# A change to a kernel

A Trainium2 kernel in raw Bass. Each change is traced through the code before it is run; then its result is given, and at the end why.

## The inputs

From the reference program:

~~~python
kernel_name = 'mk_cond_resid_d2_seqx_r4_60f772'
~~~

The reference program's inputs, by name, type and shape:

~~~text
x: float32 [4, 512, 512]
cond_2048: float32 [4, 512]
L0_cond_W_emb: float32 [512, 1024]
L0_cond_b_emb: float32 [1024]
L0_cond_g_norm: float32 [512]
L0_cond_W_qkv: float32 [512, 1536]
L0_cond_g_q: float32 [32]
L0_cond_g_k: float32 [32]
L0_cond_W_out: float32 [512, 512]
L1_cond_W_ih: float32 [512, 1536]
L1_cond_W_hh: float32 [512, 1536]
L1_cond_b_ih: float32 [1536]
L1_cond_b_hh: float32 [1536]
~~~

## The kernel

This version passes the check below. Parts that the changes do not touch are left out, as marked.

~~~python
from contextlib import ExitStack
import concourse.bass as bass
from concourse import mybir
ALU = mybir.AluOpType
ACT = mybir.ActivationFunctionType
F32 = mybir.dt.float32
F32R = mybir.dt.float32r
AX_X = mybir.AxisListType.X
P = 128
B, T, D = 4, 512, 512
HEADS = 16
DH = D // HEADS
KT = D // P
TT = T // P
G = HEADS // 4
EPS = 1e-6
BLK = P // B
QD = 32
N_TILES = G * TT
N_QUADS = G * TT
LAG = 6
N_SLOTS = N_QUADS + LAG + 1
N_BLK = T // BLK
RING = 36
HIST = 16
ENTRY = 3 * 17
GCOL = 3 * P
LEAD = 6
ADD = 8
def attention_gru_kernel(nc, x, cond, W_emb, b_emb, g_norm, W_qkv, g_q, g_k, W_out,
                         W_ih, W_hh, b_ih, b_hh, out):
    with ExitStack() as ctx:
        def sb(name, shape):
            return ctx.enter_context(nc.sbuf_tensor(name, shape, F32))
        def sem(name):
            return ctx.enter_context(nc.semaphore(name))
        wqkv = sb("wqkv", [P, KT, 3 * D])
        whh = wqkv
        wout = sb("wout", [P, KT, D])
        wih = sb("wih", [P, KT, 3 * D])
        ident = sb("ident", [P, P])
        ident_r = ctx.enter_context(nc.sbuf_tensor("ident_r", [P, P], F32R))
        g_row = sb("g_row", [P, 2, 4, DH])
        condT = sb("condT", [P, KT, B])
        bembT = sb("bembT", [P, 2 * KT])
        gnT = sb("gnT", [P, KT])
        mod_all = sb("mod_all", [P, B, 2 * KT])
        mod_b = sb("mod_b", [P, 2 * KT])
        b_in = sb("b_in", [P, GCOL])
        b_hid = sb("b_hid", [P, GCOL])
        x1T = sb("x1T", [P, KT, B, T])
        wemb = x1T[:].rearrange("p k b t -> p (k b t)")[:, 0:KT * 2 * D].rearrange("p (k n) -> p k n", k=KT)
        xb = sb("xb", [P, TT, D])
        xr = sb("xr", [P, TT, D])
        xT = sb("xT", [P, KT, T])
        ssq = sb("ssq", [P, TT])
# ... lines 57 to 74 left out
        hist_flat = xb_flat[:, D:D + HIST * ENTRY]
        gate_cols = lambda ap, g, j: ap.rearrange("p (g c j x) -> p g c j x", c=KT, j=4, x=QD)[:, g, :, j, :]
        rT = sb("rT", [P, P])
        znT = sb("znT", [P, 2, P])
        r_pair = sb("r_pair", [P, 16, 2])
        v_pair = sb("v_pair", [P, 16, 2])
        t_z = sb("t_z", [P, 2, 8])
        z_trip = sb("z_trip", [P, 16, 3])
        with ExitStack() as attention_only:
            stacks = attention_only.enter_context(nc.sbuf_tensor("stacks", [P, 2, 2, 4, T], F32R))
            probs = attention_only.enter_context(nc.sbuf_tensor("probs", [P, 4, T], F32))
            probsT = attention_only.enter_context(nc.sbuf_tensor("probsT", [P, 4, TT, P], F32))
            v_sb = attention_only.enter_context(nc.sbuf_tensor("v_sb", [P, G, TT, P], F32))
            xnT = attention_only.enter_context(nc.sbuf_tensor("xnT", [P, KT, T], F32))
            split = attention_only.enter_context(nc.sbuf_tensor("split", [P, 2, 4, 4, DH], F32R))
            sq = attention_only.enter_context(nc.sbuf_tensor("sq", [P, 2, 2 * P], F32))
            embT = sq[:, 0, :]
        seeds = sb("seeds", [P, RING, GCOL])
        gi_image = sb("gi_image", [P, 2 * B, GCOL])
        gi_spill = nc.dram_tensor("gi_spill", (P, 2 * B, GCOL), F32, kind="Internal").ap()
        ps = ctx.enter_context(nc.psum_tensor("ps", [P, 8, 512], F32))
        SC, PO, PJ, PM = (0, 1, 2, 3), 4, (5, 6), 7
        pj = lambda n: SC[n] if n < 4 else PJ[n % 2]
        X_BANKS = (PO, PJ[0], PJ[1], PM)
        GI_BANKS, ROW_BANK = (6, 7), 7
        (ld_cond, ld_emb, ld_wqkv, ld_wout, ld_wih, ld_whh, ld_bias, ld_gi, ld_x, ld_g, st_gi, st_out) = (
            sem(n) for n in ("ld_cond", "ld_emb", "ld_wqkv", "ld_wout", "ld_wih", "ld_whh", "ld_bias", "ld_gi",
                             "ld_x", "ld_g", "st_gi", "st_out"))
        s = {n: sem(n) for n in (
            "ident_zero", "ident_ready", "identr_ready", "emb_done", "bemb1", "gn_ready", "pm_zero", "embT_done", "mod_ready", "gk_ready",
            "ssq_done", "rstd_done", "modb_ready", "xr_ready", "xn_ps", "xnT_dve", "xnT_act", "x_ps",
            "xT_ready", "out_sent", "pool_waited",
            "proj_done", "sq_done", "ss_done", "recip_done", "half_ready", "norm_done", "high_done", "split_ready", "ms_done", "qkms_done", "qkrs_done", "qn_done", "tq_done", "tk_done", "qT_ready", "kT_ready",
            "s_done", "max_done", "exp_done", "pt_done", "ptev_dve", "ptev_act",
            "rexp_done", "rtr_done", "r_ready", "pv_done", "oT_ready", "ox_ready", "y_done", "x1_ready",
            "bias_ready", "image_clear", "seeds_clear", "hid_n_ready", "pairs_ready", "banks_open", "gi_done", "gi_evac", "seeded", "h_a", "h_b",
            "r_sum", "zna_sum", "znb_sum", "rT_ready", "znaT_ready", "znbT_ready", "tr_done", "r_ready_gru", "va_done", "vb_done",
            "tza_done", "tzb_done", "za_done", "zb_done", "na_done", "nb_done", "out_added", "rows_ps", "rows_ready")}
        def step_banks(step):
            first = 3 * (step % 2)
            return first, first + 1, first + 2
        def seed_parts(block_no):
            first, parts, done = block_no * BLK % RING, [], 0
            while done < BLK:
                count = min(BLK - done, RING - (first + done) % RING)
                parts.append(((first + done) % RING, done, count))
                done += count
            return parts
        def gi_landed(block_no):
            return 16 * sum(4 * len(seed_parts(n)) for n in range(block_no + 1))
        def elements(step, half):
            first = step % HIST * ENTRY + 3 + 24 * half
            return hist_flat[:, first:first + 24]
        def next_elements(step, half):
            first = (step + 1) % HIST * ENTRY + 3 + 24 * half - 1
            return hist_flat[:, first:first + 24]
        block = ctx.enter_context(nc.Block())
        @block.sync
        def _(sp):
            nat = lambda w: w.rearrange("(k p) n -> p k n", p=P)
            sp.dma_start(xb[:], x[0].rearrange("(t p) f -> p t f", p=P)).then_inc(ld_x, 16)
            sp.dma_start(wemb, nat(W_emb)).then_inc(ld_emb, 16)
            sp.wait_ge(ld_emb, 16)
            sp.dma_start(wqkv[:], nat(W_qkv)).then_inc(ld_wqkv, 16)
            for b in range(B):
                sp.wait_ge(s["xT_ready"], (b * KT + KT))
                if b < B - 1:
                    sp.dma_start(xb[:], x[b + 1].rearrange("(t p) f -> p t f", p=P)).then_inc(ld_x, 16)
            def send_gi(n):
                sp.wait_ge(s["gi_evac"], 3 * B * (n + 1))
                if n > 0:
                    sp.wait_ge(ld_gi, gi_landed(n - 1))
                sp.dma_start(gi_spill, gi_image[:]).then_inc(st_gi, 16)
                sp.wait_ge(st_gi, 16 * (n + 1))
                if n > 0:
                    sp.wait_ge(s["seeded"], (n + 1) * BLK - RING)
                for first, done, count in seed_parts(n):
                    for j in range(4):
                        sp.dma_start(seeds[QD * j:QD * j + 2 * B, first:first + count, :],
                                     gi_spill[QD * j + done:QD * j + done + count].rearrange("t r n -> r t n")
                                     ).then_inc(ld_gi, 16)
            def send_rows(m):
                sp.wait_ge(s["rows_ready"], KT * (m + 1))
                for b in range(B):
                    sp.dma_start(out[b, m * BLK:m * BLK + BLK, :], out_rows[BLK * b:BLK * b + BLK, :]).then_inc(st_out, 16)
            sp.wait_ge(s["seeds_clear"], 2)
            send_gi(0)
            for m in range(N_BLK):
                if m + 1 < N_BLK:
                    send_gi(m + 1)
                if m > 0:
                    send_rows(m - 1)
            send_rows(N_BLK - 1)
            sp.wait_ge(st_out, 16 * B * N_BLK)
        @block.gpsimd
        def _(pool):
            def await_on_pool(semaphore, value):
                pool.wait_ge(semaphore, value)
                pool.sem_inc(s["pool_waited"], 1)
# ... lines 174 to 178 left out
            def rms_of_rows(batch):
                await_on_pool(s["ssq_done"], (batch + 1))
                nc.gpsimd.tensor_scalar(ms[:], ssq[:], D * EPS, None, ALU.add).then_inc(s["ms_done"], 1)
                await_on_pool(s["ms_done"], (batch + 1))
                nc.gpsimd.tensor_tensor(rstd[:], ms[:], half_neg[:, 0:TT], ALU.pow).then_inc(s["rstd_done"], 1)
            await_on_pool(s["half_ready"], 1)
            rms_of_rows(0)
            pool.dma_start(wout[:], W_out.rearrange("(k p) n -> p k n", p=P)).then_inc(ld_wout, 16)
            pool.dma_start(wih[:], W_ih.rearrange("(k p) n -> p k n", p=P)).then_inc(ld_wih, 16)
            for j in range(4):
                quarter = slice(QD * j, QD * j + QD)
                for tile, source in ((b_in, b_ih), (b_hid, b_hh)):
                    pool.dma_start(tile[quarter, :].rearrange("p (n x) -> p n x", x=QD),
                                   source.rearrange("(n j x) -> j n x", j=4, x=QD)[j].partition_broadcast(QD)
                                   ).then_inc(ld_bias, 16)
            await_on_pool(s["gk_ready"], 1)
            for b in range(B):
# ... lines 196 to 209 left out
                nc.gpsimd.tensor_tensor(xT[:].rearrange("p k t -> p (k t)"), xT[:].rearrange("p k t -> p (k t)"),
                                        oT[:].rearrange("p k t -> p (k t)"), ALU.add).then_inc(s["ox_ready"], 1)
            nc.gpsimd.memset(seeds[:, RING // 2:RING, :], 0.0).then_inc(s["seeds_clear"], 1)
            await_on_pool(s["proj_done"], B * N_TILES)
            pool.dma_start(whh[:], W_hh.rearrange("(k p) n -> p k n", p=P)).then_inc(ld_whh, 16)
        @block.tensor
        def _(pe):
            def transpose(dst, src):
                return nc.tensor.transpose(dst, src, ident[:])
            pe.wait_ge(ld_cond, 16 * (KT + 2))
            pe.wait_ge(ld_emb, 16)
            pe.wait_ge(s["pm_zero"], 1)
            for k in range(KT):
                for j in range(4):
                    last = nc.tensor.matmul(ps[QD * j:QD * j + B, PM, 0:2 * P], condT[:, k, :],
                                            wemb[:, k, :].rearrange("p (c j x) -> p c j x", c=2 * KT, j=4)[:, :, j, :],
                                            start=(k == 0), stop=(k == KT - 1), tile_position=(0, QD * j))
            last.then_inc(s["emb_done"], 1)
            pe.wait_ge(s["ident_ready"], 1)
            pe.wait_ge(s["identr_ready"], 1)
            pe.wait_ge(s["mod_ready"], 1)
            for b in range(B):
# ... lines 232 to 238 left out
                for c in range(KT):
                    for t in range(TT):
                        last = transpose(ps[:, X_BANKS[c], P * t:P * t + P], xb[:, t, P * c:P * c + P])
                    last.then_inc(s["x_ps"], 1)
                pe.wait_ge(ld_wqkv, 16)
                def transpose_stack(qk, i, bank):
                    for hh in range(4):
                        last = nc.tensor.transpose(ps[:, bank, P * hh:P * hh + P].bitcast(F32R),
                                                   split[:, qk, hh].rearrange("p c d -> p (c d)"), ident_r[:])
                    last.then_inc(s[("tq_done", "tk_done")[qk]], 1)
                for slot in range(N_SLOTS):
                    n, i, m = slot, slot - 2, slot - LAG
                    def transpose_rexp():
                        pe.wait_ge(s["rexp_done"], (b * N_QUADS + m))
                        transpose(ps[:, PJ[slot % 2], 3 * P:4 * P], rexp[:]).then_inc(s["rtr_done"], 1)
                    def project(k):
                        g, t = divmod(n, TT)
                        return nc.tensor.matmul(ps[:, pj(n), 0:3 * P], xnT[:, k, P * t:P * t + P],
                                                wqkv[:, k, :].rearrange("p (a g n) -> p a g n", a=3, g=G)[:, :, g, :],
                                                start=(k == 0), stop=(k == KT - 1))
                    def transpose_q():
                        pe.wait_ge(s["kT_ready"], (b * N_TILES + i))
                        pe.wait_ge(s["split_ready"], (b * N_TILES + (i + 1)))
                        transpose_stack(0, i, PM)
                    if slot > LAG and i < N_TILES:
                        transpose_q()
                    if 0 <= m - 1 and (i < N_TILES or m == N_QUADS):
                        transpose_rexp()
                    if 0 <= m < N_QUADS:
                        g, q = divmod(m, TT)
                        if q == 0:
                            pe.wait_ge(s["kT_ready"], (b * N_TILES + (TT * g + TT)))
                        for hh in range(4):
# ... lines 272 to 277 left out
                            nc.tensor.matmul(ps[:, SC[hh], :], stacks[:, g % 2, 0, hh, P * q:P * q + P], stacks[:, g % 2, 1, hh, :],
                                             start=True, stop=True).then_inc(s["s_done"], 1)
                            if hh == 0 and i >= N_TILES:
                                transpose_rexp()
                    if slot == LAG:
                        transpose_q()
                    if 0 <= m - 1 < N_QUADS:
                        g, q = divmod(m - 1, TT)
                        if q == 0:
                            pe.wait_ge(s["oT_ready"], (b * G + (g + 1)))
                        pe.wait_ge(s["ptev_dve"], (b * (2 * N_QUADS) + 2 * m))
                        pe.wait_ge(s["ptev_act"], (b * (2 * N_QUADS) + 2 * m))
                        for kc in range(TT):
                            for hh in range(4):
                                last = nc.tensor.matmul(
                                    ps[QD * hh:QD * hh + QD, PO, P * q:P * q + P],
                                    v_sb[:, g, kc, QD * hh:QD * hh + QD], probsT[:, hh, kc, :],
                                    start=(kc == 0), stop=(kc == TT - 1), tile_position=(0, QD * hh))
                        last.then_inc(s["pv_done"], 1)
                    if slot >= LAG and i < N_TILES:
                        pe.wait_ge(s["qT_ready"], (b * N_TILES + (i + 1)))
                        transpose_stack(1, i, PM)
# ... lines 300 to 311 left out
                    for hh in range(4):
                        if 0 <= m < N_QUADS:
# ... lines 314 to 316 left out
                            last.then_inc(s["pt_done"], 1)
                        if n < N_TILES and hh == 1:
                            project(1)
                    if n < N_TILES:
                        project(2)
                        project(3).then_inc(s["proj_done"], 1)
                    if slot < LAG and 0 <= i:
                        if i == 0:
                            pe.wait_ge(s["xT_ready"], (b * KT + KT))
# ... lines 326 to 329 left out
                        transpose_stack(1, i, PO)
                pe.wait_ge(ld_wout, 16)
                pe.wait_ge(s["oT_ready"], (b * G + (G + 1)))
                for c in range(KT):
                    for k in range(KT):
                        last = nc.tensor.matmul(ps[:, SC[c], :], wout[:, k, P * c:P * c + P], oT[:, k, :],
                                                start=(k == 0), stop=(k == KT - 1))
                    last.then_inc(s["y_done"], 1)
            pe.wait_ge(ld_wih, 16)
            pe.wait_ge(ld_whh, 16)
            def gi_piece(k, gates, b, block_no, bank):
                first, width = (0, 2 * P) if gates == GATES_RZ else (2 * P, P)
                for j in range(4):
                    last = nc.tensor.matmul(ps[QD * j:QD * j + QD, bank, first:first + width],
                                            x1T[:, k, b, BLK * block_no:BLK * block_no + BLK],
                                            gate_cols(wih[:, k, :], gates, j), start=(k == 0), stop=(k == KT - 1),
                                            tile_position=(0, QD * j))
                return last
            GATES_RZ, GATE_N = slice(0, 2), 2
            PIECES = [[(k, GATES_RZ)] for k in range(KT)] + [[(0, GATE_N), (1, GATE_N)], [(2, GATE_N), (3, GATE_N)]]
            def hidden_side(bank, gates, chunks, step, half):
                for k in (2 * half, 2 * half + 1):
                    first = step % HIST * ENTRY + 3 * (1 + B * k) + 1
                    for j in range(4):
                        weights = whh[:, k, :].rearrange("p (g c j x) -> p g c j x", c=KT, j=4, x=QD)[:, gates, chunks, j, :]
                        last = nc.tensor.matmul(ps[QD * j:QD * j + B, bank, 0:P],
                                                hist_flat[:, first:first + 3 * B - 2:3], weights,
                                                start=False, stop=False, skip_group_check=True, tile_position=(0, QD * j))
                return last
            R_GATE, ZN_GATES = 0, slice(1, 3)
            ALL_CHUNKS, CHUNKS_A, CHUNKS_B = slice(0, 4), slice(0, 2), slice(2, 4)
            pe.wait_ge(s["x1_ready"], (B + 1) * KT)
            for bank in range(6):
                for j in range(4):
                    last = nc.tensor.matmul(ps[QD * j:QD * j + B, bank, 0:P], ident[:, 0:B], ident[:],
                                            start=True, stop=True, tile_position=(0, QD * j))
            last.then_inc(s["banks_open"], 1)
            for n, b in ((0, 0), (0, 1), (0, 2), (0, 3), (1, 0)):
                if B * n + b >= 2:
                    pe.wait_ge(s["gi_evac"], 3 * (B * n + b - 1))
                for piece in PIECES:
                    for k, gates in piece:
                        last = gi_piece(k, gates, b, n, GI_BANKS[b % 2])
                last.then_inc(s["gi_done"], 1)
            def rows_of_block(m, c):
                for b in range(B):
                    last = nc.tensor.matmul(ps[BLK * b:BLK * b + BLK, ROW_BANK, P * c:P * c + P],
                                            x1T[:, c, b, BLK * m:BLK * m + BLK], ident[:], start=True, stop=True,
                                            tile_position=(0, BLK * b))
                return last
            for step in range(T):
                m, u = divmod(step, BLK)
                r_bank, zna_bank, znb_bank = step_banks(step)
                pe.wait_ge(s["h_a"], step + 1)
                pe.wait_ge(s["seeded"], step + 1)
                hidden_side(r_bank, R_GATE, ALL_CHUNKS, step, 0)
                hidden_side(zna_bank, ZN_GATES, CHUNKS_A, step, 0)
                pe.wait_ge(s["h_b"], step + 1)
                hidden_side(r_bank, R_GATE, ALL_CHUNKS, step, 1).then_inc(s["r_sum"], 1)
                hidden_side(zna_bank, ZN_GATES, CHUNKS_A, step, 1).then_inc(s["zna_sum"], 1)
                hidden_side(znb_bank, ZN_GATES, CHUNKS_B, step, 0)
                hidden_side(znb_bank, ZN_GATES, CHUNKS_B, step, 1).then_inc(s["znb_sum"], 1)
                ahead, q = divmod(step + LEAD, BLK)
                n = ahead + 1
                if n < N_BLK and q < 6 * B and step + LEAD >= 6:
                    b, i = divmod(q, 6)
                    if i == 0:
                        pe.wait_ge(s["gi_evac"], 3 * (B * n + b - 1))
                        if b == 1 and n >= 3:
                            pe.wait_ge(s["rows_ready"], KT * (n - 2))
                    for k, gates in PIECES[i]:
                        last = gi_piece(k, gates, b, n, GI_BANKS[b % 2])
                    if i == 5:
                        last.then_inc(s["gi_done"], 1)
                if m > 0 and 21 <= u < 21 + KT:
                    if u == 21:
                        pe.wait_ge(s["out_added"], BLK // ADD * m)
                        if m + 1 == N_BLK:
                            pe.wait_ge(s["rows_ready"], KT * (m - 1))
                        else:
                            pe.wait_ge(s["gi_evac"], 3 * B * (m + 2))
                    rows_of_block(m - 1, u - 21).then_inc(s["rows_ps"], 1)
            pe.wait_ge(s["out_added"], T // ADD)
            pe.wait_ge(s["rows_ready"], KT * (N_BLK - 1))
            for c in range(KT):
                rows_of_block(N_BLK - 1, c).then_inc(s["rows_ps"], 1)
        @block.scalar
        def _(act):
            for k in range(KT):
                act.dma_start(condT[:, k, :], cond[:, P * k:P * k + P].rearrange("b p -> p b"),
                             allow_slow_non_contiguous=True).then_inc(ld_cond, 16)
            act.dma_start(bembT[:], b_emb.rearrange("(k p) -> p k", p=P), allow_slow_non_contiguous=True).then_inc(ld_cond, 16)
            act.dma_start(gnT[:], g_norm.rearrange("(k p) -> p k", p=P), allow_slow_non_contiguous=True).then_inc(ld_cond, 16)
            for hh in range(4):
                act.dma_start(g_row[:, 0, hh, :], g_q.partition_broadcast(P)).then_inc(ld_g, 16)
                act.dma_start(g_row[:, 1, hh, :], g_k.partition_broadcast(P)).then_inc(ld_g, 16)
            def sum_squares():
                for t in range(TT):
                    last = nc.scalar.activation(xr[:, t, :], xb[:, t, :], ACT.Square, accum_out=ssq[:, t:t + 1])
                last.then_inc(s["ssq_done"], 1)
            act.wait_ge(ld_x, 16)
            sum_squares()
            act.wait_ge(ld_g, 128)
            nc.scalar.mul(g_row[:, 1], g_row[:, 1], DH ** 0.5).then_inc(s["gk_ready"], 1)
            for b in range(B):
# ... lines 435 to 444 left out
                for slot in range(N_SLOTS):
                    j, i, m = slot - 1, slot - 2, slot - LAG
                    if 0 <= j < N_TILES:
                        g, t = divmod(j, TT)
                        act.wait_ge(s["proj_done"], (b * N_TILES + (j + 1)))
                        nc.scalar.activation(v_sb[:, g, t, :], ps[:, pj(j), 2 * P:3 * P], ACT.Copy)
# ... lines 451 to 453 left out
                    def evacuate_stack(qk, i, bank):
                        g, t = divmod(i, TT)
                        act.wait_ge(s[("tq_done", "tk_done")[qk]], (b * N_TILES + (i + 1)))
                        nc.scalar.activation(stacks[:, g % 2, qk, :, P * t:P * t + P],
                                             ps[:, bank, :].rearrange("p (h t) -> p h t", h=4),
                                             ACT.Copy).then_inc(s[("qT_ready", "kT_ready")[qk]], 1)
                    if 3 <= slot <= LAG:
                        evacuate_stack(0, slot - 3, PM)
                        evacuate_stack(1, slot - 3, PO)
                    if slot >= LAG and i < N_TILES:
                        evacuate_stack(0, i, PM)
                    if 0 <= m - 1 < N_QUADS:
                        g, q = divmod(m - 1, TT)
                        act.wait_ge(s["rtr_done"], (b * N_QUADS + m))
                        nc.scalar.activation(rT_sb[:, g % 2, P * q:P * q + P], ps[:, PJ[slot % 2], 3 * P:4 * P],
                                             ACT.Copy).then_inc(s["r_ready"], 1)
                    if 0 <= m < N_QUADS:
                        for hh in range(4):
                            if hh == 2 and i < N_TILES:
                                evacuate_stack(1, i, PM)
                            act.wait_ge(s["max_done"], (b * (4 * N_QUADS) + (4 * m + hh + 1)))
                            nc.scalar.activation(probs[:, hh, :], ps[:, SC[hh], :], ACT.Exp,
                                                 bias=negmax[:, m % 2, hh:hh + 1],
                                                 accum_out=sums[:, m % 2, hh:hh + 1]).then_inc(s["exp_done"], 1)
                        for hh in (2, 3):
                            act.wait_ge(s["pt_done"], (b * (4 * N_QUADS) + (4 * m + hh + 1)))
                            nc.scalar.activation(probsT[:, hh, :, :].rearrange("p k q -> p (k q)"), ps[:, SC[hh], :],
                                                 ACT.Copy).then_inc(s["ptev_act"], 1)
                if b < B - 1:
                    act.wait_ge(ld_x, (b * 16 + 32))
                    sum_squares()
            def seed(step):
                nc.scalar.activation(ps[:, 3 * (step % 2):3 * (step % 2) + 3, 0:P],
                                     seeds[:, step % RING, :].rearrange("p (u n) -> p u n", u=3),
                                     ACT.Copy).then_inc(s["seeded"], 1)
            def copy_rows(c):
                nc.scalar.activation(out_rows[:, P * c:P * c + P], ps[:, ROW_BANK, P * c:P * c + P],
                                     ACT.Copy).then_inc(s["rows_ready"], 1)
            act.wait_ge(s["banks_open"], 1)
            act.wait_ge(s["pairs_ready"], 1)
            act.wait_ge(ld_gi, gi_landed(0))
            seed(0)
            seed(1)
            for step in range(T):
                m, u = divmod(step, BLK)
                act.wait_ge(s["rT_ready"], step + 1)
                nc.scalar.activation(r_pair[:, :, 1].rearrange("p (c b) -> p c b", b=B), rT[:].rearrange("p (c r) -> p c r", r=QD)[:, :, 0:B],
                                     ACT.Tanh, scale=0.5).then_inc(s["tr_done"], 1)
                act.wait_ge(s["tr_done"], step + 1)
                nc.scalar.activation(r_pair[:, :, 1], r_pair[:, :, 1], ACT.Copy, bias=0.5,
                                     scale=0.5).then_inc(s["r_ready_gru"], 1)
                for half, names in ((0, ("znaT_ready", "tza_done", "va_done", "na_done")),
                                    (1, ("znbT_ready", "tzb_done", "vb_done", "nb_done"))):
                    transposed, tz_name, v_name, n_name = names
                    act.wait_ge(s[transposed], step + 1)
                    nc.scalar.activation(t_z[:, half, :], znT[:, half, 0:16:2], ACT.Tanh, scale=0.5).then_inc(s[tz_name], 1)
                    act.wait_ge(s[v_name], step + 1)
                    nc.scalar.activation(elements(step, half).rearrange("p (e s) -> p e s", s=3)[:, :, 0:3:2],
                                         v_pair[:, 8 * half:8 * half + 8, 1].unsqueeze(2).broadcast_to([P, 8, 2]),
                                         ACT.Tanh).then_inc(s[n_name], 1)
                if step + 2 < T:
                    if (step + 2) % BLK == 0:
                        act.wait_ge(ld_gi, gi_landed((step + 2) // BLK))
                    seed(step + 2)
                if m > 0 and 26 <= u < 26 + KT:
                    c = u - 26
                    if c == 0:
                        act.wait_ge(st_out, 16 * B * (m - 1))
                    act.wait_ge(s["rows_ps"], KT * (m - 1) + KT)
                    copy_rows(c)
            act.wait_ge(st_out, 16 * B * (N_BLK - 1))
            for c in range(KT):
                act.wait_ge(s["rows_ps"], KT * N_BLK)
                copy_rows(c)
        @block.vector
        def _(dve):
            prime = (("x1_ready", KT), ("oT_ready", 1))
            for name, count in prime:
                dve.sem_inc(s[name], count)
            def over_rms(batch):
                dve.wait_ge(s["rstd_done"], (batch + 1))
                for t in range(TT):
                    nc.vector.tensor_scalar(xr[:, t, :], xb[:, t, :], rstd[:, t:t + 1], None, ALU.mult).then_inc(s["xr_ready"], 1)
            nc.vector.memset(ps[:, PM, :], 0.0).then_inc(s["pm_zero"], 1)
            dve.wait_ge(s["ident_ready"], 1)
            nc.vector.tensor_copy(ident_r[:], ident[:]).then_inc(s["identr_ready"], 1)
            dve.wait_ge(ld_cond, 16 * (KT + 2))
            nc.vector.tensor_scalar_add(bembT[:, 0:KT], bembT[:, 0:KT], 1.0).then_inc(s["bemb1"], 1)
            nc.vector.tensor_scalar_mul(gnT[:], gnT[:], D ** 0.5).then_inc(s["gn_ready"], 1)
# ... lines 543 to 548 left out
            for c in range(KT):
                nc.vector.tensor_scalar(mod_all[:, :, c], embT[:, QD * c:QD * c + B], bembT[:, c:c + 1], gnT[:, c:c + 1],
                                        ALU.add, ALU.mult)
                last = nc.vector.tensor_scalar(mod_all[:, :, KT + c], embT[:, QD * (KT + c):QD * (KT + c) + B],
                                               bembT[:, KT + c:KT + c + 1], None, ALU.add)
            last.then_inc(s["mod_ready"], 1)
            dve.wait_ge(s["mod_ready"], 1)
            for b in range(B):
# ... lines 557 to 579 left out
                for slot in range(N_SLOTS):
# ... lines 581 to 587 left out
                    if 0 <= m < N_QUADS:
# ... lines 589 to 597 left out
                        nc.vector.reciprocal(recip[:], sums[:, m % 2, :]).then_inc(s["recip_done"], 1)
                    if LAG <= slot and j < N_TILES:
                        over_qk_rms(j)
                    if 0 <= m < N_QUADS:
# ... lines 602 to 604 left out
                        nc.vector.tensor_copy(rexp[:].rearrange("p (h d) -> p h d", d=DH),
                                              recip[:].unsqueeze(2).broadcast_to([P, 4, DH])).then_inc(s["rexp_done"], 1)
                    if 0 <= m - 1 < N_QUADS and (m - 1) % TT == TT - 1:
                        dve.wait_ge(s["pv_done"], (b * N_QUADS + m))
                        dve.wait_ge(s["r_ready"], (b * N_QUADS + m))
# ... lines 610 to 612 left out
                else:
                    nc.vector.memset(seeds[:, 0:RING // 2, :], 0.0).then_inc(s["seeds_clear"], 1)
                dve.wait_ge(s["ox_ready"], (b + 1))
                for c in range(KT):
                    dve.wait_ge(s["y_done"], (b * KT + (c + 1)))
                    nc.vector.tensor_tensor(x1T[:, c, bass.ds(b, 1), :], ps[:, SC[c]:SC[c] + 1, :], xT[:, c:c + 1, :],
                                            ALU.add).then_inc(s["x1_ready"], 1)
            dve.wait_ge(ld_bias, 16 * 8)
            nc.vector.tensor_tensor(b_in[:, 0:2 * P], b_in[:, 0:2 * P], b_hid[:, 0:2 * P], ALU.add).then_inc(s["bias_ready"], 1)
            halves = lambda ap: ap.rearrange("p (h n) -> p h n", h=2)
# ... lines 623 to 635 left out
            dve.sem_inc(s["h_b"], 1)
            def evacuate_gi(b, part, bank):
                psum = ps[:, bank, P * part:P * part + P]
                bias = b_in[:, P * part:P * part + P]
                if part == 0:
                    op = nc.vector.tensor_tensor(gi_image[:, b, 0:P], psum, bias, ALU.add)
                else:
                    op = nc.vector.tensor_tensor(gate_of_row((b, B + b)[part - 1], part - 1), halves(psum), halves(bias), ALU.add)
                op.then_inc(s["gi_evac"], 1)
            def add_out(first):
                at = first % HIST
                entries = (at + 1) % HIST
                x1_part = x1T[:].rearrange("p c b t -> p (c b) t")[:, :, first:first + ADD]
                if entries + ADD <= HIST:
                    pieces = ((0, ADD, entries),)
                else:
                    pieces = ((0, HIST - entries, entries), (HIST - entries, ADD, 0))
                for lo, hi, entry in pieces:
                    h_part = hist[:, entry:entry + hi - lo, 1:17, 1].rearrange("p t e -> p e t")
                    last = nc.vector.tensor_tensor(x1_part[:, :, lo:hi], x1_part[:, :, lo:hi], h_part, ALU.add)
                last.then_inc(s["out_added"], 1)
            for b in range(B):
                dve.wait_ge(s["gi_done"], b + 1)
                for part in range(3):
                    evacuate_gi(b, part, GI_BANKS[b % 2])
            for step in range(T):
                m, u = divmod(step, BLK)
                r_bank, zna_bank, znb_bank = step_banks(step)
                def transpose_zn(half, bank):
                    return nc.vector.transpose(
                        znT[:, half, :].rearrange("p (r k b s) -> p k r s b", r=4, k=4, b=B, s=2), ps[:, bank, 0:P])
                def candidate(half):
                    first = 16 * half
                    return nc.vector.tensor_tensor_scan(
                        v_pair[:].rearrange("p e s -> p (e s)")[:, first:first + 16],
                        r_pair[:].rearrange("p e s -> p (e s)")[:, first:first + 16],
                        znT[:, half, 16:32], 0.0, ALU.mult, ALU.add)
                def z_gate(half):
                    return nc.vector.tensor_scalar(z_trip[:, 8 * half:8 * half + 8, 2], t_z[:, half, :], 0.5, 0.5,
                                                   ALU.mult, ALU.add)
                def new_state(half):
                    return nc.vector.tensor_tensor_scan(
                        next_elements(step, half), z_trip[:].rearrange("p e s -> p (e s)")[:, 24 * half:24 * half + 24],
                        elements(step, half), 0.0, ALU.mult, ALU.add)
# ... lines 680 to 683 left out
                dve.wait_ge(s["r_ready_gru"], step + 1)
                dve.wait_ge(s["znaT_ready"], step + 1)
                candidate(0).then_inc(s["va_done"], 1)
                dve.wait_ge(s["tza_done"], step + 1)
                z_gate(0).then_inc(s["za_done"], 1)
                dve.wait_ge(s["na_done"], step + 1)
                dve.wait_ge(s["za_done"], step + 1)
                new_state(0).then_inc(s["h_a"], 1)
                dve.wait_ge(s["znb_sum"], step + 1)
                transpose_zn(1, znb_bank).then_inc(s["znbT_ready"], 1)
                dve.wait_ge(s["znbT_ready"], step + 1)
                candidate(1).then_inc(s["vb_done"], 1)
                dve.wait_ge(s["tzb_done"], step + 1)
                z_gate(1).then_inc(s["zb_done"], 1)
                dve.wait_ge(s["nb_done"], step + 1)
                dve.wait_ge(s["zb_done"], step + 1)
                new_state(1).then_inc(s["h_b"], 1)
                if m + 1 < N_BLK:
                    b, part = divmod(u, 6)
                    if b < B and part < 3:
                        if part == 0:
                            dve.wait_ge(s["gi_done"], B * (m + 1) + b + 1)
                            if b == 0:
                                dve.wait_ge(st_gi, 16 * (m + 1))
                        evacuate_gi(b, part, GI_BANKS[b % 2])
                if step % ADD == 1 and step > ADD:
                    dve.wait_ge(s["h_a"], step)
                    dve.wait_ge(s["h_b"], step)
                    add_out(step - 1 - ADD)
            dve.wait_ge(s["h_a"], T + 1)
            dve.wait_ge(s["h_b"], T + 1)
            add_out(T - ADD)
_INS = ["x", "cond_2048", "L0_cond_W_emb", "L0_cond_b_emb", "L0_cond_g_norm", "L0_cond_W_qkv", "L0_cond_g_q",
        "L0_cond_g_k", "L0_cond_W_out", "L1_cond_W_ih", "L1_cond_W_hh", "L1_cond_b_ih", "L1_cond_b_hh"]
def kernel(**inputs):
    import numpy as _np
    import concourse.bacc as _bacc
    from concourse import mybir as _mybir
    from concourse.bass_utils import run_bass_kernel_spmd as _run
    nc = _bacc.Bacc("TRN2", target_bir_lowering=False, num_devices=1)
    arrays, args = {}, []
    for name in _INS:
        a = _np.ascontiguousarray(inputs[name])
        arrays[f"in_{name}"] = a
        args.append(nc.dram_tensor(f"in_{name}", a.shape, _mybir.dt.from_np(a.dtype), kind="ExternalInput").ap())
    args.append(nc.dram_tensor("out_0", (B, T, D), F32, kind="ExternalOutput").ap())
    attention_gru_kernel(nc, *args)
    r = _run(nc, [arrays], core_ids=[0])
    return r.results[0]["out_0"]
~~~

## The check

Each version is built for the chip and then run in the instruction-level simulator with its race detector on. The run must end, and the outputs must be finite and agree with the reference within bounds. A version can fail by a data race, a semaphore race, a deadlock, NaN or inf, wrong values, a read of memory that it has not written, or a refusal by the build. The simulator fills memory that was never written with NaN and refuses most reads of bytes that still belong to an earlier tile. The race detector takes semaphore waits and drains, with what follows from them, as order. Queue order serves between TensorE's matmuls and transposes, except in the row-tile case below; on another engine it does not order a compute instruction's write after an earlier compute instruction's read, whatever the distance. It also counts as data races, when nothing orders them, two engines on one PSUM bank and 32-partition quadrant, reads included; two matmuls from different row tiles of one tiling mode into one bank and quadrant; and two Pool instructions in which different Q7 cores both read or both write the same 16 partitions, the cores being counted from each operand's start partition. A wait on an engine's compute instruction covers its earlier compute instructions. Most reads of SBUF or PSUM bytes last written under another tensor's name are refused, padding included.

## Change 1, to the kernel above

~~~diff
--- before.py
+++ after.py
@@ -21,11 +21,12 @@
 LAG = 6
 N_SLOTS = N_QUADS + LAG + 1
 N_BLK = T // BLK
-RING = 36
+RING = 44
 HIST = 16
 ENTRY = 3 * 17
 GCOL = 3 * P
-LEAD = 6
+LEAD = 12
+WAVE = BLK // 2
 ADD = 8
 def attention_gru_kernel(nc, x, cond, W_emb, b_emb, g_norm, W_qkv, g_q, g_k, W_out,
                          W_ih, W_hh, b_ih, b_hh, out):
@@ -36,7 +37,6 @@
             return ctx.enter_context(nc.semaphore(name))
         wqkv = sb("wqkv", [P, KT, 3 * D])
         whh = wqkv
-        wout = sb("wout", [P, KT, D])
         wih = sb("wih", [P, KT, 3 * D])
         ident = sb("ident", [P, P])
         ident_r = ctx.enter_context(nc.sbuf_tensor("ident_r", [P, P], F32R))
@@ -89,6 +89,7 @@
             split = attention_only.enter_context(nc.sbuf_tensor("split", [P, 2, 4, 4, DH], F32R))
             sq = attention_only.enter_context(nc.sbuf_tensor("sq", [P, 2, 2 * P], F32))
             embT = sq[:, 0, :]
+            wout = attention_only.enter_context(nc.sbuf_tensor("wout", [P, KT, D], F32))
         seeds = sb("seeds", [P, RING, GCOL])
         gi_image = sb("gi_image", [P, 2 * B, GCOL])
         gi_spill = nc.dram_tensor("gi_spill", (P, 2 * B, GCOL), F32, kind="Internal").ap()
@@ -97,8 +98,8 @@
         pj = lambda n: SC[n] if n < 4 else PJ[n % 2]
         X_BANKS = (PO, PJ[0], PJ[1], PM)
         GI_BANKS, ROW_BANK = (6, 7), 7
-        (ld_cond, ld_emb, ld_wqkv, ld_wout, ld_wih, ld_whh, ld_bias, ld_gi, ld_x, ld_g, st_gi, st_out) = (
-            sem(n) for n in ("ld_cond", "ld_emb", "ld_wqkv", "ld_wout", "ld_wih", "ld_whh", "ld_bias", "ld_gi",
+        (ld_cond, ld_emb, ld_wqkv, ld_wout, ld_wih, ld_whh, ld_bias, ld_gi_early, ld_gi_late, ld_x, ld_g, st_gi, st_out) = (
+            sem(n) for n in ("ld_cond", "ld_emb", "ld_wqkv", "ld_wout", "ld_wih", "ld_whh", "ld_bias", "ld_gi_early", "ld_gi_late",
                              "ld_x", "ld_g", "st_gi", "st_out"))
         s = {n: sem(n) for n in (
             "ident_zero", "ident_ready", "identr_ready", "emb_done", "bemb1", "gn_ready", "pm_zero", "embT_done", "mod_ready", "gk_ready",
@@ -113,15 +114,14 @@
         def step_banks(step):
             first = 3 * (step % 2)
             return first, first + 1, first + 2
-        def seed_parts(block_no):
-            first, parts, done = block_no * BLK % RING, [], 0
-            while done < BLK:
-                count = min(BLK - done, RING - (first + done) % RING)
-                parts.append(((first + done) % RING, done, count))
-                done += count
-            return parts
-        def gi_landed(block_no):
-            return 16 * sum(4 * len(seed_parts(n)) for n in range(block_no + 1))
+        def seed_parts(wave):
+            first = wave * WAVE % RING
+            count = min(WAVE, RING - first)
+            done = wave % 2 * WAVE
+            return [part for part in ((first, done, count), (0, done + count, WAVE - count)) if part[2] > 0]
+        ld_gi = (ld_gi_early, ld_gi_late)
+        def gi_landed(wave):
+            return 16 * sum(4 * len(seed_parts(w)) for w in range(wave % 2, wave + 1, 2))
         def elements(step, half):
             first = step % HIST * ENTRY + 3 + 24 * half
             return hist_flat[:, first:first + 24]
@@ -143,16 +143,18 @@
             def send_gi(n):
                 sp.wait_ge(s["gi_evac"], 3 * B * (n + 1))
                 if n > 0:
-                    sp.wait_ge(ld_gi, gi_landed(n - 1))
+                    sp.wait_ge(ld_gi_early, gi_landed(2 * n - 2))
+                    sp.wait_ge(ld_gi_late, gi_landed(2 * n - 1))
                 sp.dma_start(gi_spill, gi_image[:]).then_inc(st_gi, 16)
                 sp.wait_ge(st_gi, 16 * (n + 1))
-                if n > 0:
-                    sp.wait_ge(s["seeded"], (n + 1) * BLK - RING)
-                for first, done, count in seed_parts(n):
-                    for j in range(4):
-                        sp.dma_start(seeds[QD * j:QD * j + 2 * B, first:first + count, :],
-                                     gi_spill[QD * j + done:QD * j + done + count].rearrange("t r n -> r t n")
-                                     ).then_inc(ld_gi, 16)
+                for wave in (2 * n, 2 * n + 1):
+                    if n > 0:
+                        sp.wait_ge(s["seeded"], (wave + 1) * WAVE - RING)
+                    for first, done, count in seed_parts(wave):
+                        for j in range(4):
+                            sp.dma_start(seeds[QD * j:QD * j + 2 * B, first:first + count, :],
+                                         gi_spill[QD * j + done:QD * j + done + count].rearrange("t r n -> r t n")
+                                         ).then_inc(ld_gi[wave % 2], 16)
             def send_rows(m):
                 sp.wait_ge(s["rows_ready"], KT * (m + 1))
                 for b in range(B):
@@ -364,7 +366,7 @@
                     last = nc.tensor.matmul(ps[QD * j:QD * j + B, bank, 0:P], ident[:, 0:B], ident[:],
                                             start=True, stop=True, tile_position=(0, QD * j))
             last.then_inc(s["banks_open"], 1)
-            for n, b in ((0, 0), (0, 1), (0, 2), (0, 3), (1, 0)):
+            for n, b in ((0, 0), (0, 1), (0, 2), (0, 3), (1, 0), (1, 1)):
                 if B * n + b >= 2:
                     pe.wait_ge(s["gi_evac"], 3 * (B * n + b - 1))
                 for piece in PIECES:
@@ -391,7 +393,7 @@
                 hidden_side(znb_bank, ZN_GATES, CHUNKS_B, step, 1).then_inc(s["znb_sum"], 1)
                 ahead, q = divmod(step + LEAD, BLK)
                 n = ahead + 1
-                if n < N_BLK and q < 6 * B and step + LEAD >= 6:
+                if n < N_BLK and q < 6 * B and step + LEAD >= 12:
                     b, i = divmod(q, 6)
                     if i == 0:
                         pe.wait_ge(s["gi_evac"], 3 * (B * n + b - 1))
@@ -401,14 +403,14 @@
                         last = gi_piece(k, gates, b, n, GI_BANKS[b % 2])
                     if i == 5:
                         last.then_inc(s["gi_done"], 1)
-                if m > 0 and 21 <= u < 21 + KT:
-                    if u == 21:
+                if m > 0 and 15 <= u < 15 + KT:
+                    if u == 15:
                         pe.wait_ge(s["out_added"], BLK // ADD * m)
                         if m + 1 == N_BLK:
                             pe.wait_ge(s["rows_ready"], KT * (m - 1))
                         else:
                             pe.wait_ge(s["gi_evac"], 3 * B * (m + 2))
-                    rows_of_block(m - 1, u - 21).then_inc(s["rows_ps"], 1)
+                    rows_of_block(m - 1, u - 15).then_inc(s["rows_ps"], 1)
             pe.wait_ge(s["out_added"], T // ADD)
             pe.wait_ge(s["rows_ready"], KT * (N_BLK - 1))
             for c in range(KT):
@@ -491,7 +493,7 @@
                                      ACT.Copy).then_inc(s["rows_ready"], 1)
             act.wait_ge(s["banks_open"], 1)
             act.wait_ge(s["pairs_ready"], 1)
-            act.wait_ge(ld_gi, gi_landed(0))
+            act.wait_ge(ld_gi_early, gi_landed(0))
             seed(0)
             seed(1)
             for step in range(T):
@@ -512,11 +514,11 @@
                                          v_pair[:, 8 * half:8 * half + 8, 1].unsqueeze(2).broadcast_to([P, 8, 2]),
                                          ACT.Tanh).then_inc(s[n_name], 1)
                 if step + 2 < T:
-                    if (step + 2) % BLK == 0:
-                        act.wait_ge(ld_gi, gi_landed((step + 2) // BLK))
+                    if (step + 2) % WAVE == 0:
+                        act.wait_ge(ld_gi[(step + 2) // WAVE % 2], gi_landed((step + 2) // WAVE))
                     seed(step + 2)
-                if m > 0 and 26 <= u < 26 + KT:
-                    c = u - 26
+                if m > 0 and 20 <= u < 20 + KT:
+                    c = u - 20
                     if c == 0:
                         act.wait_ge(st_out, 16 * B * (m - 1))
                     act.wait_ge(s["rows_ps"], KT * (m - 1) + KT)
@@ -654,8 +656,10 @@
                     h_part = hist[:, entry:entry + hi - lo, 1:17, 1].rearrange("p t e -> p e t")
                     last = nc.vector.tensor_tensor(x1_part[:, :, lo:hi], x1_part[:, :, lo:hi], h_part, ALU.add)
                 last.then_inc(s["out_added"], 1)
-            for b in range(B):
-                dve.wait_ge(s["gi_done"], b + 1)
+            for n, b in ((0, 0), (0, 1), (0, 2), (0, 3), (1, 0)):
+                dve.wait_ge(s["gi_done"], B * n + b + 1)
+                if n == 1:
+                    dve.wait_ge(st_gi, 16)
                 for part in range(3):
                     evacuate_gi(b, part, GI_BANKS[b % 2])
             for step in range(T):
@@ -698,14 +702,15 @@
                 dve.wait_ge(s["nb_done"], step + 1)
                 dve.wait_ge(s["zb_done"], step + 1)
                 new_state(1).then_inc(s["h_b"], 1)
-                if m + 1 < N_BLK:
-                    b, part = divmod(u, 6)
-                    if b < B and part < 3:
-                        if part == 0:
-                            dve.wait_ge(s["gi_done"], B * (m + 1) + b + 1)
-                            if b == 0:
-                                dve.wait_ge(st_gi, 16 * (m + 1))
-                        evacuate_gi(b, part, GI_BANKS[b % 2])
+                ahead, q = divmod(step + LEAD - 6, BLK)
+                b, part = divmod(q, 6)
+                n = ahead + 1
+                if n < N_BLK and b < B and part < 3 and step + LEAD - 6 >= 6:
+                    if part == 0:
+                        dve.wait_ge(s["gi_done"], B * n + b + 1)
+                        if b == 0:
+                            dve.wait_ge(st_gi, 16 * n)
+                    evacuate_gi(b, part, GI_BANKS[b % 2])
                 if step % ADD == 1 and step > ADD:
                     dve.wait_ge(s["h_a"], step)
                     dve.wait_ge(s["h_b"], step)
~~~

### Trace

1. Hunks in order.
 - Constants: `RING` 36→44, `LEAD` 6→12, new `WAVE` = 16.
 - `wout` leaves the permanent tensors and becomes the last tensor of `attention_only`.
 - `ld_gi` splits into `ld_gi_early` and `ld_gi_late`.
 - `seed_parts` and `gi_landed` now count 16-step waves.
 - `send_gi` waits on both semaphores and sends two waves per block.
 - PE: prologue gains gi piece (1,1); the guard becomes 12; rows move from u=21 to u=15 (bank 7).
 - ACT: first wait is early, seed waits come every 16 steps, row copies move to u=20.
 - DVE: prologue evacuates (1,0) with a `st_gi` wait; in-loop evacuation uses `step + LEAD - 6`.

2. Space and overlap, bytes per partition from the start of `attention_only`: stacks 0–32768, probs –40960, probsT –49152, v_sb –57344, xnT –65536, split –69632, sq –71680, wout –79872. After the inner stack closes: seeds 44·1536 = 67584, so 0–67584; gi_image 12288, so 67584–79872. Both ends meet at 79872. Before, wout's 8192 plus 71680 was also 79872, so the peak does not grow.

3. Does clearing seeds destroy `wout` while the last y projection still reads it? DVE memsets seeds before its `y_done` waits, and Pool memsets the rest just after `ox_ready`. Seeds ends at 67584 and wout starts at 71680, so neither memset touches wout. What overlaps wout is gi_image 71680–79872.

4. Who first writes gi_image, and when? In the printed lines, `evacuate_gi` on DVE, in program order after `dve.wait_ge(s["y_done"], (b * KT + (c + 1)))` for b=3, c=3, which is 16. That wait covers every PE read of wout. The clearing write that `image_clear` names is not printed (kernel, partly left out); the printed DVE stretch before the evacuations, after the y waits, has the omitted lines. The printed Pool tail clears only seeds. The split tail and sq, also under gi_image, are used before the last transposes, hence before those y matmuls.

5. The seeds halves moved. DVE clears slots 0–21, bytes 0–33792: stacks plus 1024 bytes of probs, which is new. Do probs readers precede it? The last slot has m−1 = 15, so DVE waits `pv_done` ≥ b·16+16; the probs transposes precede that matmul on PE, and a wait on an engine's compute instruction covers its earlier compute instructions. ACT's writes reach PE before the transposes. Ordered.

6. Pool clears 33792–67584, newly all of xnT and 2048 bytes of split. Its preceding add reads all of oT, whose last part DVE forms after that same `pv_done`. PE's projections and split transposes come earlier still, and the writers of those tensors were awaited by PE. The Pool wait on oT itself is in left-out lines, but the unchanged add needs it, and the old Pool memset already covered probsT, which the last PV reads. The two memsets meet at slot 22 and do not overlap.

7. Wave arithmetic. Wave 0: (0,0,16). Wave 1: (16,16,16). Wave 2: first 32, count 12, parts (32,0,12) and (0,12,4). Wave 3: first 48%44=4, (4,16,16). Wave 31: first 496%44=12, (12,16,16). Source rows `QD * j + done` stay inside 0–31 of quarter j. Overwrite guards: wave 2 waits seeded 4 and reuses slots 0–3; wave 3 waits 20 and reuses 4–19; wave 31 waits 468 and reuses steps 452–467. Each is exact.

8. Can a wait on a landed count be met by the wrong increments? `gi_landed(2)` = 16·(4+8) = 192 on early. Waves 2n and 2n+1 may be in flight together, but on different semaphores. Wave w+2 is issued only after `send_gi` has waited for both previous waves in full. The Trainium skill's DMA page says two DMAs in flight sharing a semaphore make partial counts meaningless; here every wait is for a complete same-parity total, so the split answers it.

9. Prologue by hand. PE (1,0) waits gi_evac 9, bank 6 after (0,2). PE (1,1) waits 12, bank 7 after (0,3). DVE evacuates the four of block 0 to 12, then waits gi_done 5 and `st_gi` 16. SP's `send_gi(0)` needs gi_evac 12 and seeds_clear 2, both available without DVE's next step. No cycle; gi_evac reaches 15. The store has finished reading gi_image before (1,0) overwrites it.

10. In-loop gi. PE step 0: 12 → n=1, b=2, i=0, waits 15: met. Step 6: b=3 waits 18; DVE step 0 has 6 → b=1, gi_done 6, evacuates at steps 0–2, reaching 18. DVE evacuates (1,2) at 6–8 (gi_done 7 from PE step 5) and (1,3) at 12–14 (gi_done 8 from PE step 11). PE step 20 starts (2,0), waits 21, set at DVE step 8. DVE step 26 waits gi_done 9 (PE step 25) and `st_gi` 32; `send_gi(1)` stores after gi_evac 24 at step 14. No piece is skipped or repeated: prologue PE ends at (1,1), DVE at (1,0). Last: n=15, b=3 on PE at 454–459, DVE 460–462, total 192.

11. Bank 7 for rows. Block m: (m+1,3) is evacuated at u=12–14; PE rows at u=15 wait `3 * B * (m + 2)`, for m=1 36, reached by DVE step 46, before PE step 47 needs anything later. `out_added` 4m comes at step 32m+1. ACT copies at u=20–23 after rows_ps counts all four; PE finished them at u=18. Next odd gi is b=1 at u=26, n=m+2, waiting rows_ready 4m, set by ACT u=23. At m=15, step 495 waits rows_ready 56, set by copies in block 14. Bank 7 therefore has one user at a time, which the PSUM page's collision rule requires.

12. Deadlock through SP? In iteration m−1, `send_gi(m)` last waits seeded 32m−12, reached at ACT step 32m−14, u=18 of block m−1. Then `send_rows(m-2)` needs the copies at u=20–23 of that block. ACT at u=20 of block m waits `st_out` for those rows, already sent. Example: m=2, ACT step 84 waits 64; SP issues rows 0 after ACT step 55. DVE step 90 waits `st_gi` 64; `send_gi(3)` stores after gi_evac 48 at step 78. The new seed waits (step 14 for wave 1, step 30 for wave 2, step 494 for wave 31) depend only on earlier seeds. No cycle.

13. x1T: does `add_out` overwrite columns still to be read by the earlier-moved gi? Block 1 is first altered at step 41; DVE waited gi_done 8 by step 12. The lead only widened. Rows read block m−1 after `out_added` 4m.

14. Weighing: no fault found in printed lines. Names used in lines 57–74 are unseen; a mention of `wout` there could break the build, but nothing printed shows one. The riskiest new overlap is gi_image over wout, closed by DVE's last `y_done` wait. The forecast is that it passes.

Verdict before the run: it passes the check (chance of passing: 87 in 100).

### Result

The version passed the check. It also gave the right result on a Trainium2 chip.

## Why change 1 passed

A near version failed with a semaphore race:

~~~text
SemaphoreRace: Activation (I-35479) waits for semaphore $107 ld_gi >= 64, which can be met by SP (I-67) (incremented it to 16), SP (I-68) (incremented it to 32), SP (I-69) (incremented it to 48), SP (I-70) (incremented it to 64) and also by SP (I-71) (incremented it to 80), SP (I-72) (incremented it to 96), SP (I-73) (incremented it to 112), SP (I-74) (incremented it to 128): on hardware the wait may pass after either.
~~~

From that version to this one:

~~~diff
--- before.py
+++ after.py
@@ -99,6 +99,6 @@
         X_BANKS = (PO, PJ[0], PJ[1], PM)
         GI_BANKS, ROW_BANK = (6, 7), 7
-        (ld_cond, ld_emb, ld_wqkv, ld_wout, ld_wih, ld_whh, ld_bias, ld_gi, ld_x, ld_g, st_gi, st_out) = (
-            sem(n) for n in ("ld_cond", "ld_emb", "ld_wqkv", "ld_wout", "ld_wih", "ld_whh", "ld_bias", "ld_gi",
+        (ld_cond, ld_emb, ld_wqkv, ld_wout, ld_wih, ld_whh, ld_bias, ld_gi_early, ld_gi_late, ld_x, ld_g, st_gi, st_out) = (
+            sem(n) for n in ("ld_cond", "ld_emb", "ld_wqkv", "ld_wout", "ld_wih", "ld_whh", "ld_bias", "ld_gi_early", "ld_gi_late",
                              "ld_x", "ld_g", "st_gi", "st_out"))
         s = {n: sem(n) for n in (
@@ -120,6 +120,7 @@
             done = wave % 2 * WAVE
             return [part for part in ((first, done, count), (0, done + count, WAVE - count)) if part[2] > 0]
+        ld_gi = (ld_gi_early, ld_gi_late)
         def gi_landed(wave):
-            return 16 * sum(4 * len(seed_parts(w)) for w in range(wave + 1))
+            return 16 * sum(4 * len(seed_parts(w)) for w in range(wave % 2, wave + 1, 2))
         def elements(step, half):
             first = step % HIST * ENTRY + 3 + 24 * half
@@ -143,5 +144,6 @@
                 sp.wait_ge(s["gi_evac"], 3 * B * (n + 1))
                 if n > 0:
-                    sp.wait_ge(ld_gi, gi_landed(2 * n - 1))
+                    sp.wait_ge(ld_gi_early, gi_landed(2 * n - 2))
+                    sp.wait_ge(ld_gi_late, gi_landed(2 * n - 1))
                 sp.dma_start(gi_spill, gi_image[:]).then_inc(st_gi, 16)
                 sp.wait_ge(st_gi, 16 * (n + 1))
@@ -153,5 +155,5 @@
                             sp.dma_start(seeds[QD * j:QD * j + 2 * B, first:first + count, :],
                                          gi_spill[QD * j + done:QD * j + done + count].rearrange("t r n -> r t n")
-                                         ).then_inc(ld_gi, 16)
+                                         ).then_inc(ld_gi[wave % 2], 16)
             def send_rows(m):
                 sp.wait_ge(s["rows_ready"], KT * (m + 1))
@@ -492,5 +494,5 @@
             act.wait_ge(s["banks_open"], 1)
             act.wait_ge(s["pairs_ready"], 1)
-            act.wait_ge(ld_gi, gi_landed(0))
+            act.wait_ge(ld_gi_early, gi_landed(0))
             seed(0)
             seed(1)
@@ -514,5 +516,5 @@
                 if step + 2 < T:
                     if (step + 2) % WAVE == 0:
-                        act.wait_ge(ld_gi, gi_landed((step + 2) // WAVE))
+                        act.wait_ge(ld_gi[(step + 2) // WAVE % 2], gi_landed((step + 2) // WAVE))
                     seed(step + 2)
                 if m > 0 and 20 <= u < 20 + KT:
~~~

The easiest place to break is the wave load. `send_gi` issues waves 2n and 2n+1 without waiting for the first to land, while ACT waits for each wave alone.

In the near version both waves incremented `ld_gi`. Wave 0 is four DMAs, so `gi_landed(0)` was 64. The message says that I-67 to I-70 can meet `ld_gi >= 64`, and so can I-71 to I-74, which are wave 1's four DMAs, the next that SP issues on `ld_gi`. ACT could then seed from slots that had not landed.

The passing version sends the increment to `ld_gi[wave % 2]`, and `gi_landed` sums same-parity waves only. A semaphore then never has two waves in flight: before the next block's waves, `send_gi` waits `ld_gi_early` for `gi_landed(2 * n - 2)` and `ld_gi_late` for `gi_landed(2 * n - 1)`. Several DMAs of one wave still share a semaphore, but each wait asks for their full total.

The kernel before the change used one `ld_gi` safely, because a block was one unit and `send_gi` waited for the preceding block's full total.

The deciding rule is in the Trainium skill's page on DMA ("DMA: Bandwidth & Descriptors"): DMAs in flight on one semaphore can fill each other's count. The message shows the checker enforcing it.

The trace in hindsight. The forecast was right. Step 8 decided it: separate semaphores, complete same-parity totals, 192 for wave 2.

Step 12 is false twice. It says 32m−12 is "reached at ACT step 32m−14, u=18"; step t ends with t+3 seeds, so it is ACT step 32m−15, u=17. It says the new seed waits "depend only on earlier seeds"; `send_gi` also waits `gi_evac`, `st_gi` and the landed counts, and SP runs `send_rows` between blocks. Neither creates a cycle.

Step 6's list of what the Pool memset newly clears is incomplete: the old one ended at byte 55296, so the last 2048 bytes of `v_sb` are new too; the last PV reads `v_sb`, so the same `pv_done` covers them.

Steps 4 and 6 rested partly on left-out lines, as did step 14's doubt about `wout` in lines 57 to 74. The pass settles that the build has no such break and that the checker found no race there.

To carry over. When one DMA batch is split into waves that are in flight together and waited for separately, check that each semaphore carries only one unfinished wave and that each wait asks for the full total of everything issued on it up to and including the wave waited for.
